# A change to a kernel

A Trainium2 kernel in raw Bass for eight cores. Each change is traced through the code before it is run; then its result is given, and at the end why.

## The inputs

From the reference program:

~~~python
kernel_name = 'mk_macaron_d1_jaxref_2048_daf3ff'
def setup_inputs(seed: int = 0):
    np.random.seed(seed)
    _w = jnp.asarray
    def _L0_attn_setup():
        import jax, jax.numpy as jnp
        import numpy as np
        HIDDEN = 2048
        NUM_HEADS = 16
        HEAD_DIM = 128
        BLOCK_SIZE = 64
        NUM_ACTIVE_BLOCKS = 4
        NEG_INF = -1e+30
        def _block_diagonal_additive_mask(seq_len: int) -> jnp.ndarray:
            bandwidth = NUM_ACTIVE_BLOCKS // 2
            bid = jnp.arange(seq_len) // BLOCK_SIZE
            active = jnp.abs(bid[:, None] - bid[None, :]) <= bandwidth
            return jnp.where(active, 0.0, NEG_INF).astype(jnp.float32)
        key = jax.random.key(seed)
        k0, k1, k2, k3, k4 = jax.random.split(key, 5)
        B, S = (2, 2048)
        scale = 1.0 / np.sqrt(HIDDEN)
        return {'hidden_states': jax.random.normal(k0, (B, S, HIDDEN), dtype=jnp.float32), 'Wq': jax.random.normal(k1, (HIDDEN, NUM_HEADS * HEAD_DIM), dtype=jnp.float32) * scale, 'Wk': jax.random.normal(k2, (HIDDEN, NUM_HEADS * HEAD_DIM), dtype=jnp.float32) * scale, 'Wv': jax.random.normal(k3, (HIDDEN, NUM_HEADS * HEAD_DIM), dtype=jnp.float32) * scale, 'Wo': jax.random.normal(k4, (NUM_HEADS * HEAD_DIM, HIDDEN), dtype=jnp.float32) * scale}
    _L0_attn_in = _L0_attn_setup()
    def _L0_ffn_setup():
        import jax, jax.numpy as jnp
        import numpy as np
        B, S, D, K, R = (4, 2048, 2048, 8, 64)
        key = jax.random.key(seed)
        ks = jax.random.split(key, 7)
        x = jax.random.normal(ks[0], (B, S, D), dtype=jnp.float32)
        U = jax.random.normal(ks[1], (K, D, R), dtype=jnp.float32) * 0.02
        V = jax.random.normal(ks[2], (K, R, D), dtype=jnp.float32) * 0.02
        W1 = jax.random.normal(ks[3], (D, D), dtype=jnp.float32) * 0.02
        b1 = jnp.zeros((D,), dtype=jnp.float32)
        W2 = jax.random.normal(ks[4], (D, K), dtype=jnp.float32) * 0.02
        b2 = jnp.zeros((K,), dtype=jnp.float32)
        return {'x': x, 'U': U, 'V': V, 'W1': W1, 'b1': b1, 'W2': W2, 'b2': b2}
    _L0_ffn_in = _L0_ffn_setup()
    _d = {
        "L0_attn_hidden_states": _L0_attn_in["hidden_states"],
        "L0_attn_Wq": _L0_attn_in["Wq"],
        "L0_attn_Wk": _L0_attn_in["Wk"],
        "L0_attn_Wv": _L0_attn_in["Wv"],
        "L0_attn_Wo": _L0_attn_in["Wo"],
        "L0_ffn_U": _L0_ffn_in["U"],
        "L0_ffn_V": _L0_ffn_in["V"],
        "L0_ffn_W1": _L0_ffn_in["W1"],
        "L0_ffn_b1": _L0_ffn_in["b1"],
        "L0_ffn_W2": _L0_ffn_in["W2"],
        "L0_ffn_b2": _L0_ffn_in["b2"],
    }
    _x0 = _d["L0_attn_hidden_states"]
    _d["L0_attn_hidden_states"] = jax.random.normal(jax.random.fold_in(jax.random.key(seed), 1), (4, 4096, 2048), dtype=_x0.dtype)
    del _x0
    return _d
~~~

## The kernel

This version passes the check below. Parts that the changes do not touch are left out, as marked.

~~~python
from collections import deque
from contextlib import ExitStack
import numpy as np
import ml_dtypes
import concourse.bass as bass
import concourse.mybir as mybir
from concourse.bass_utils import run_bass_kernel_spmd
F32 = mybir.dt.float32
BF16 = mybir.dt.bfloat16
AF = mybir.ActivationFunctionType
ALU = mybir.AluOpType
AX = mybir.AxisListType
BF = ml_dtypes.bfloat16
D = 2048
NT = 17
NQ = 16
NEG = -1.0e30
EPS = 1e-5
QSCALE = float(128 ** -0.5)
GROUPS = [(0, 3), (3, 2), (5, 3), (8, 3), (11, 3), (14, 3)]
QGROUPS = [(0, 3), (3, 2), (5, 3), (8, 3), (11, 3), (14, 2)]
NG = 6
GROUP_OF = {t: g for g, (a, n) in enumerate(GROUPS) for t in range(a, a + n)}
PAIRS = 8
class Signal:
    def __init__(self, h, name, known):
        self.h, self.name, self.n, self.at, self.known = h, name, 0, {}, known
    def mark(self, key, by=1):
        self.n += by
        self.at[key] = self.n
        return self.h, by
    def of(self, key):
        if self.known is None:
            return 1
        return self.known[self.name][key]
class Waiter:
    def __init__(self, e):
        self.e, self.seen = e, {}
    def wait_ge(self, sig, key):
        v = sig.of(key)
        if self.seen.get(sig.name, 0) < v:
            self.seen[sig.name] = v
            self.e.wait_ge(sig.h, v)
    def own(self, sig):
        if self.seen.get(sig.name, 0) < sig.n:
            self.seen[sig.name] = sig.n
            self.e.wait_ge(sig.h, sig.n)
def tiles(L, g):
    a, n = (GROUPS if L == "a" else QGROUPS)[g]
    return range(a, a + n)
def schedule():
    steps = []
    go = steps.append
    bank = {"at": 0, "of": 5, "last": [None] * 5}
    def r(evict):
        i = bank["at"]
        bank["at"] = (i + 1) % bank["of"]
        before, bank["last"][i] = bank["last"][i], evict
        return i, before
# ... lines 60 to 65 left out
    xslot = {}
    lg_late = {"a": None, "c": None}
    soft = set()
    soft_at = [None]
    def load_x(t, w1=None):
        s, before = xs.popleft()
        xslot[("a", t)] = s
        go(("load_x", t, s, before, w1))
    def ln_stats(k, L, ts, use):
        go(("ln_stats", k, L, tuple(ts), use))
    def ln_apply(k, L, i, t, use):
        n = xn[L]
        xn[L] = n + 1
        go(("ln_apply", k, L, i, t, use, n))
        return n
    def ln_turn(L, n, dst, g, w, i, t, use):
        for half in range(2):
            go(("ln_turn", L, n, half, dst, g, w, i, t, use, tb["n"]))
            tb["n"] += 1
    def w1(L, g, e):
        i, before = r(("act_h", (L, g, e)))
        s = hs[L]
        hs[L] += 1
        go(("w1", L, g, e, i, before))
        logits(L)
        go(("relu", L, g, e, i, s))
        lg_late[L] = (g, e, s)
    def logits(L):
        if lg_late[L] is not None:
            g, e, s = lg_late[L]
            lg_late[L] = None
            go(("logits", L, g, e, s, soft_at[0]))
    def softmax(L, g):
        soft.add((L, g))
        soft_at[0] = (L, g)
        go(("softmax", L, g))
# ... lines 102 to 105 left out
        def z(t, i):
            s = zs[L]
            zs[L] += 1
            go(("z", L, g, t, i, s))
            return s
        def zturn(t, s):
            k = zts[L]
            zts[L] += 1
            go(("zturn", L, g, t, s, tb["n"], k))
            tb["n"] += 1
            return k
# ... lines 117 to 136 left out
    def ln2_do(g, i):
        t = GROUPS[g][0] + i
        n = ln_apply(1, "a", i, t, "ln2")
        xs.append((xslot[("a", t)], t))
        return n
# ... lines 142 to 144 left out
        def begin():
            ln_stats(1, "a", tiles("a", g), "ln2")
            for i in range(min(2, n)):
                kept[i] = ln2_do(g, i)
        def one(i):
            def run():
                ln_turn("a", kept[i], "xn2s", g, n, i, GROUPS[g][0] + i, "ln2")
                if i == n - 1:
                    go(("store_xn2", g))
                if i == 0 and n == 3:
                    kept[2] = ln2_do(g, 2)
            return run
# ... lines 157 to 161 left out
        def begin():
            ln_stats(0, "a", tiles("a", g), "ln1")
            for i in range(min(2, n)):
                kept[i] = ln_apply(0, "a", i, a + i, "ln1")
        def one(i):
            def run():
                ln_turn("a", kept[i], "xnT", g, n, i, a + i, "ln1")
                if i == 0 and n == 3:
                    kept[2] = ln_apply(0, "a", 2, a + 2, "ln1")
            return run
# ... lines 172 to 207 left out
    for g in range(2, NG):
# ... lines 209 to 215 left out
            def more_x(g=g):
                for t in tiles("a", g + 1):
                    if ("a", t) not in xslot:
                        load_x(t)
# ... lines 220 to 230 left out
        for e in range(1, 16):
            w1("a", g, e)
            for f in hooks.pop(e, []):
                f()
        if g + 1 < NG:
            vu("a", g, lambda: w1("a", g + 1, 0))
        else:
            go(("load_xn2T", 4, 15))
            vu("a", g, lambda: logits("a"))
    begin, turns = ln2_part(NG - 1)
    begin()
    events = {}
    slot = [0]
    bank["of"] = 4
    bank["at"] %= 4
    tb["first"]["attention"] = tb["n"]
    units = [0]
    def between():
        for f in events.pop(slot[0], []):
            f()
        slot[0] += 1
    def start_unit(k, pr, t):
        u = units[0]
        units[0] += 1
        events.setdefault(k + 6, []).append(lambda: go(("store_o", u, pr, t)))
        events.setdefault(k + 4, []).append(lambda: go(("values", u, pr, t)))
        events.setdefault(k, []).append(lambda: go(("scores", u, pr, t)))
    ready_after = [(0, 2), (2, 4), (4, 7), (7, 10), (10, 13), (13, 16)]
    for pr in range(PAIRS):
        for g in range(NG):
            work = [("k", 0), ("k", 1), ("q", 0), ("q", 1)]
            work += [("v", k) for k in range(GROUPS[g][1])]
            for n, (kind, k) in enumerate(work):
                i, before = r(("dve_q" if kind == "q" else "act_kv", (kind, pr, g, k)))
                go(("proj", kind, pr, g, k, i, before))
                if pr == 0 and g == 0:
                    if n >= 4:
                        turns[n - 4]()
                    if n == 6:
                        go(("mask",))
                        go(("slabs", 1))
                        go(("load_xn2T", 5, None))
                if n == 0 and g == 0:
                    if 0 < pr < PAIRS - 1:
                        go(("slabs", pr + 1))
                    elif pr == PAIRS - 1:
                        go(("load_wo", 0))
                between()
            for i, t in enumerate(range(*ready_after[g])):
                start_unit(slot[0] + 2 * i, pr, t)
            if pr == PAIRS - 1 and g in (1, 2, 4):
                go(("load_wo", {1: 1, 2: 2, 4: 3}[g]))
    xc_free = deque([(0, "proj", PAIRS - 2, 5), (1, "proj", PAIRS - 1, 4)])
    xc_free.extend((s, "proj", PAIRS - 1, 5) for s in (2, 3, 4, 5, 6))
    loaded = set()
    def load_x1(t):
        s, *before = xc_free.popleft()
        xslot[("c", t)] = s
        loaded.add(t)
        go(("load_x1", t, s, tuple(before)))
    def wo(t, cg):
        i, before = r(("dve_x2", (t, cg)))
        go(("wo", t, cg, i, before))
    def store_x2(t):
        go(("store_x2", t))
        xc_free.append((xslot[("c", t)], "x2", t))
    for g in (0, 1):
        go(("load_o", g))
    for t in range(0, 5):
        load_x1(t)
    for cg in range(4):
        for t in range(3):
            wo(t, cg)
            between()
    while events:
        between()
    xc_free.append((7, "attention"))
    go(("load_w1c", 0))
    for t in range(3):
        store_x2(t)
    last = 11
    for t in range(3, last):
        for cg in range(4):
            g = GROUP_OF[t]
            a, n = QGROUPS[g]
            if cg == 0 and t == a:
                go(("load_o", g + 1))
                for q in tiles("c", g + 1):
                    if q not in loaded and len(xc_free):
                        load_x1(q)
            if cg == 0:
                for q in range(t + 1, min(t + 5, NQ)):
                    if q not in loaded and len(xc_free):
                        load_x1(q)
            wo(t, cg)
# ... lines 326 to 340 left out
    where = {4: 0, 5: 1, 0: 0, 1: 1, 2: 0, 3: 1}
    def load_x2(t):
        s, *before = xc_free.popleft()
        xslot[("c", t)] = s
        go(("load_x2", t, s, tuple(before)))
# ... lines 346 to 349 left out
        def begin():
            ln_stats(0, "c", tiles("c", g), "ln3")
            for i in range(min(2, n)):
                kept[i] = ln_apply(0, "c", i, a + i, "ln3")
        def one(i):
            def run():
                ln_turn("c", kept[i], "xnT", g, n, i, a + i, "ln3")
                if i == 0 and n == 3:
                    kept[2] = ln_apply(0, "c", 2, a + 2, "ln3")
            return run
# ... lines 360 to 405 left out
def emit(known):
    nc = bass.Bass("TRN2", target_bir_lowering=False)
    steps, xslot, where, tb_first, n_units = schedule()
    dx = nc.dram_tensor("x", [NT * 128, D], F32, kind="ExternalInput")
    dw1 = nc.dram_tensor("w1", [D, D], F32, kind="ExternalInput")
    dwq = nc.dram_tensor("wq", [D, D], F32, kind="ExternalInput")
    dwk = nc.dram_tensor("wk", [D, D], F32, kind="ExternalInput")
    dwv = nc.dram_tensor("wv", [D, D], F32, kind="ExternalInput")
    dwo = nc.dram_tensor("wo", [D, D], F32, kind="ExternalInput")
    dvf = nc.dram_tensor("vflat", [D, 512], F32, kind="ExternalInput")
    duf = nc.dram_tensor("uflat", [512, D], F32, kind="ExternalInput")
    dw2 = nc.dram_tensor("w2p", [128, 128], F32, kind="ExternalInput")
    db1 = nc.dram_tensor("b1t", [128, 16], F32, kind="ExternalInput")
    db2 = nc.dram_tensor("b2b", [128, 8], F32, kind="ExternalInput")
    didb = nc.dram_tensor("d_idb", [128, 128], BF16, kind="ExternalInput")
    dy = nc.dram_tensor("y", [NQ * 128, D], F32, kind="ExternalOutput")
    x1d = nc.dram_tensor("x1d", [NQ * 128, D], F32, kind="Internal")
    x2d = nc.dram_tensor("x2d", [NQ * 128, D], F32, kind="Internal")
    xn2d = nc.dram_tensor("xn2d", [128, 16 * NT * 128], BF16, kind="Internal")
    od = nc.dram_tensor("od", [NQ * 128, D], BF16, kind="Internal")
    ctx = ExitStack()
    base = (nc.sbuf_base + 31) // 32 * 32
    def at(name, off, cols, dt):
        return nc.alloc_sbuf_tensor_at(name, [128, cols], dt, offset=base + off)
    def psum(name, cols):
        return ctx.enter_context(nc.psum_tensor(name, [128, cols], F32))
    sigs = {}
    def S(name):
        if name not in sigs:
            sigs[name] = Signal(ctx.enter_context(nc.semaphore(name)), name, known)
        return sigs[name]
    def view(t, off, *dims):
        return bass.AP(t, off, [[t.ap().ap[0][0], 128], *[list(d) for d in dims]])
    W1a = [at(f"W1a{s}", 16384 * s, 8192, BF16) for s in range(4)]
    Va = at("Va", 65536, 8192, BF16)
    Ua = at("Ua", 81920, 8192, BF16)
    Xa = [at(f"Xa{s}", 98304 + 8192 * s, D, F32) for s in range(7)]
    xnTa = [at(f"xnTa{s}", 155648 + 12288 * s, 16 * 384, BF16) for s in range(2)]
    xn2s = at("xn2s", 180224, 16 * 384, BF16)
    xna = [at(f"xna{s}", 192512 + 4096 * s, D, BF16) for s in range(2)]
    hTa = [at(f"hTa{s}", 200704 + 768 * s, 384, BF16) for s in range(3)]
    zta = [at(f"zta{s}", 203008 + 1024 * s, 512, BF16) for s in range(2)]
    zTa = [at(f"zTa{s}", 205056 + 1024 * s, 512, BF16) for s in range(3)]
    xoff = [0, 12288, 20480, 32768, 45056, 57344]
    xn2T = [at(f"xn2T{g}", xoff[g], 16 * 128 * GROUPS[g][1], BF16) for g in range(NG)]
    P = [at(f"P{s}", 73728 + 1536 * s, 768, BF16) for s in range(3)]
    PT = [at(f"PT{s}", 78336 + 1536 * s, 768, BF16) for s in range(3)]
    ost = [at(f"ost{s}", 82944 + 512 * s, 256, BF16) for s in range(4)]
    slab = [122880, 98304]
    wS = {(n, s): at(f"w{n}S{s}", slab[s] + 8192 * j, 4096, BF16)
          for j, n in enumerate("kqv") for s in range(2)}
    kqv = [147456, 173056]
    Kb = [at(f"Kb{s}", kqv[s], 2 * NT * 128, BF16) for s in range(2)]
    Vb = [at(f"Vb{s}", kqv[s] + 8704, NT * 256, BF16) for s in range(2)]
    Qb = [at(f"Qb{s}", kqv[s] + 17408, 2 * NQ * 128, BF16) for s in range(2)]
    woff = [122880, 0, 16384, 32768]
    Wo = [at(f"Wo{s}", woff[s], 8192, BF16) for s in range(4)]
    Ob = [at(f"Ob{s}", 147456 + 12288 * s, 16 * 384, BF16) for s in range(2)]
    xcoff = [139264, 49152, 57344, 98304, 106496, 114688, 65536, 90112]
    Xc = [at(f"Xc{i}", o, D, F32) for i, o in enumerate(xcoff)]
    W1c = [at(f"W1c{s}", o, 8192, BF16) for s, o in enumerate((73728, 122880, 0, 16384))]
    Vc = at("Vc", 147456, 8192, BF16)
# ... lines 468 to 474 left out
    def tiny(name, cols, dt):
        size = cols * (4 if dt == F32 else 2)
        t = at(name, small[0], cols, dt)
        small[0] += (size + 31) // 32 * 32
        return t
# ... lines 480 to 491 left out
    R = [psum(f"R{i}", 512) for i in range(5)]
# ... lines 493 to 495 left out
    X = {"a": Xa, "c": Xc}
    W1 = {"a": W1a, "c": W1c}
    V = {"a": Va, "c": Vc}
    U = {"a": Ua, "c": Uc}
    xnT = {"a": xnTa, "c": xnTc}
    xnb = {"a": xna, "c": xnc}
    hT = {"a": hTa, "c": hTc}
    zt = {"a": zta, "c": ztc}
    zTb = {"a": zTa, "c": zTc}
    def xbuf(L, t):
        return X[L][xslot[(L, t)]]
    def xnt(L, g):
        return xnT[L][g % 2] if L == "a" else xnT[L][where[g]]
    def w_cols(dram, col0, width):
        n = dram.shape[1]
        return bass.AP(dram, col0, [[n, 128], [128 * n, 16], [1, width]])
    def w_rows(dram, row0):
        return bass.AP(dram, row0 * D, [[D, 128], [128 * D, 4], [1, D]])
    def wcol(t, off, width):
        return view(t, off, (512, 16), (1, width))
    def unit(t):
        j0 = 1 if t == 0 else 0
        return j0, j0 * 128, 384 - j0 * 128
    last_unit = {}
    unit_of = {}
    for st in steps:
        if st[0] == "scores":
            last_unit[st[2]] = st[1]
            unit_of[(st[2], st[3])] = st[1]
    last_v = {"a": {}, "c": {}}
    for st in steps:
        if st[0] == "v":
            last_v[st[1]][st[2]] = (st[1], st[2], st[3])
    soft_order = {L: [st[2] for st in steps if st[0] == "softmax" and st[1] == L] for L in "ac"}
    def o_stores(t):
        u = unit_of[(PAIRS - 1, t)]
        return [(f"o_stored{v % 4}", v) for v in range(u - 3, u + 1)]
    before_c = {0: 4, 1: 5, 2: 0, 3: 1}
    def w1_key(e):
        return ("lo" if e % 4 < 2 else "hi", e // 4)
    def sync(e):
        sp = Waiter(e)
        for st in steps:
            kind = st[0]
            if kind == "load_x":
                _, t, s, before, w1 = st
                if before is not None:
                    sp.wait_ge(S("dve_xn"), ("ln2", before))
                    if before < NQ:
                        sp.wait_ge(S(f"x1_stored{s}"), before)
                if w1 is not None:
                    sp.wait_ge(S("w1_loaded_a" + ("lo0" if w1 == 0 else "lo1")), w1)
                e.dma_start(Xa[s][:, :], dx[t * 128:(t + 1) * 128, :]).then_inc(
                    *S(f"x_loaded{s}").mark(t, 16))
            elif kind == "store" and st[1] == "a":
                t = st[2]
                if t < NQ:
                    sp.wait_ge(S("dve_u"), ("a", t, 3))
                    s = xslot[("a", t)]
                    e.dma_start(x1d[t * 128:(t + 1) * 128, :], Xa[s][:, :]).then_inc(
                        *S(f"x1_stored{s}").mark(t, 16))
            elif kind == "store_xn2":
                g = st[1]
                a, n = GROUPS[g]
                sp.wait_ge(S("act_turned"), ("ln2", a + n - 1, 1))
                e.dma_start(bass.AP(xn2d, a * 128, [[16 * NT * 128, 128], [NT * 128, 16],
                                                    [1, n * 128]]),
                            view(xn2s, 0, (n * 128, 16), (1, n * 128))).then_inc(
                    *S(f"xn2_stored{g}").mark(g, 16))
            elif kind == "load_xn2T":
                _, g, after = st
                a, n = GROUPS[g]
                if after is None:
                    sp.wait_ge(S("pe_v"), last_v["a"][NG - 1])
                    sp.wait_ge(S("pe_w1"), ("a", NG - 1, 15))
                else:
                    sp.wait_ge(S("pe_w1"), ("a", NG - 1, after))
                sp.wait_ge(S(f"xn2_stored{g}"), g)
                e.dma_start(view(xn2T[g], 0, (n * 128, 16), (1, n * 128)),
                            bass.AP(xn2d, a * 128, [[16 * NT * 128, 128], [NT * 128, 16],
                                                    [1, n * 128]])).then_inc(
                    *S(f"xn2T_loaded{g}").mark(g, 16))
            elif kind == "scores":
                _, u, pr, t = st
                sp.wait_ge(S("act_p"), (u, 1))
                if u >= 3:
                    sp.wait_ge(S("pe_o"), u - 3)
                e.dma_start_transpose(view(PT[u % 3], 0, (128, 6), (1, 128)),
                                      P[u % 3][:, :]).then_inc(
                    *S(f"p_turned{u % 3}").mark(u, 16))
            elif kind == "store_o":
                _, u, pr, t = st
                sp.wait_ge(S("dve_o"), u)
                e.dma_start(od[t * 128:(t + 1) * 128, pr * 256:(pr + 1) * 256],
                            ost[u % 4][:, :]).then_inc(*S(f"o_stored{u % 4}").mark(u, 16))
            elif kind in ("load_x1", "load_x2"):
                _, t, s, before = st
                if before[0] == "proj":
                    sp.wait_ge(S("pe_proj"), before[1:])
                elif before[0] == "attention":
                    sp.wait_ge(S("pe_o"), n_units - 1)
                    for name, u in o_stores(NQ - 1):
                        sp.wait_ge(S(name), u)
                elif before[0] == "x2":
                    sp.wait_ge(S(f"x2_stored{s}"), before[1])
                else:
                    sp.wait_ge(S(f"y_stored{s}"), before[1])
                src = x1d if kind == "load_x1" else x2d
                if kind == "load_x1":
                    sp.wait_ge(S(f"x1_stored{xslot[('a', t)]}"), t)
                else:
                    sp.wait_ge(S(f"x2_stored{x2_slot[t]}"), t)
                e.dma_start(Xc[s][:, :], src[t * 128:(t + 1) * 128, :]).then_inc(
                    *S(f"xc_loaded{s}").mark((kind, t), 16))
            elif kind == "load_o":
                g = st[1]
                a, n = QGROUPS[g]
                if g < 2:
                    sp.wait_ge(S("pe_o"), last_unit[PAIRS - 2])
                else:
                    sp.wait_ge(S("pe_wo"), (sum(QGROUPS[g - 2]) - 1, 3))
                for name, u in o_stores(a + n - 1):
                    sp.wait_ge(S(name), u)
                for i in range(n):
                    e.dma_start_transpose(
# ... lines 621 to 623 left out
            elif kind == "store_x2":
                t = st[1]
                s = x2_slot[t]
                sp.wait_ge(S("dve_x2"), (t, 3))
                e.dma_start(x2d[t * 128:(t + 1) * 128, :], Xc[s][:, :]).then_inc(
                    *S(f"x2_stored{s}").mark(t, 16))
            elif kind == "store":
                t = st[2]
                s = xslot[("c", t)]
                sp.wait_ge(S("dve_u"), ("c", t, 3))
                e.dma_start(dy[t * 128:(t + 1) * 128, :], Xc[s][:, :]).then_inc(
                    *S(f"y_stored{s}").mark(t, 16))
        for t in range(NQ):
            sp.wait_ge(S(f"y_stored{xslot[('c', t)]}"), t)
    def gpsimd(e):
        gp = Waiter(e)
        for st in steps:
            kind = st[0]
            if kind == "weights_a":
# ... lines 643 to 650 left out
                e.dma_start(wcol(Va, 0, 512), w_cols(dvf, 0, 512)).then_inc(
                    *S("v_loaded_a").mark(0, 16))
                e.dma_start(view(Ua, 0, (D, 4), (1, D)), w_rows(duf, 0)).then_inc(
                    *S("u_loaded_a").mark(0, 16))
            elif kind == "slabs":
                pr = st[1]
                s = pr % 2
                if pr < 2:
                    for t in ((10, 11, 12) if pr == 0 else (14, 15, 16)):
                        if t < NQ:
                            gp.wait_ge(S(f"x1_stored{xslot[('a', t)]}"), t)
                        gp.wait_ge(S("dve_xn"), ("ln2", t))
                else:
                    gp.wait_ge(S("pe_proj"), (pr - 2, NG - 1))
                for n, src in (("k", dwk), ("q", dwq), ("v", dwv)):
                    e.dma_start(view(wS[(n, s)], 0, (256, 16), (1, 256)),
                                w_cols(src, pr * 256, 256)).then_inc(
                        *S(f"slab_{n}{s}").mark(pr, 16))
            elif kind == "load_wo":
                cg = st[1]
                gp.wait_ge(S("pe_proj"), (PAIRS - 2, 5) if cg == 0 else
                           (PAIRS - 1, {1: 1, 2: 2, 3: 4}[cg]))
                e.dma_start(wcol(Wo[cg], 0, 512), w_cols(dwo, cg * 512, 512)).then_inc(
                    *S(f"wo_loaded{cg}").mark(cg, 16))
            elif kind == "load_w1c":
                s = st[1]
                if s == 0:
                    gp.wait_ge(S("pe_o"), n_units - 1)
                    for name, u in o_stores(NQ - 1):
                        gp.wait_ge(S(name), u)
                else:
                    gp.wait_ge(S("pe_wo"), (NQ - 1, s - 1))
                e.dma_start(wcol(W1c[s], 0, 512), w_cols(dw1, s * 512, 512)).then_inc(
                    *S(f"w1_loaded_clo{s}").mark(s, 16))
            elif kind == "weights_c":
                gp.wait_ge(S("pe_wo"), (NQ - 1, 3))
                e.dma_start(wcol(Vc, 0, 512), w_cols(dvf, 0, 512)).then_inc(
                    *S("v_loaded_c").mark(0, 16))
                e.dma_start(view(Uc, 0, (D, 4), (1, D)), w_rows(duf, 0)).then_inc(
                    *S("u_loaded_c").mark(0, 16))
    def tensor(e):
        pe = Waiter(e)
        def turn_bank(n):
            if n == tb_first["last"] or n == tb_first["last"] + 1:
                pe.wait_ge(S("act_p"), (n_units - 1, 1))
            elif n >= 2:
                pe.wait_ge(S("act_turned"), ("n", n - 2))
            pe.wait_ge(S("const_idb"), 0)
        for st in steps:
# ... lines 700 to 712 left out
            elif kind == "w1":
# ... lines 714 to 723 left out
                for c in range(16):
                    ins = e.matmul(R[i][:, 0:w],
                                   W1[L][e1 // 4][:, c * 512 + (e1 % 4) * 128:
                                                  c * 512 + (e1 % 4 + 1) * 128],
                                   src[:, c * w:(c + 1) * w], start=(c == 0), stop=(c == 15))
                ins.then_inc(*S("pe_w1").mark((L, g, e1)))
            elif kind == "logits":
                _, L, g, e1, s, softmax_before = st
# ... lines 732 to 746 left out
            elif kind == "v":
# ... lines 748 to 752 left out
                for c in range(16):
                    ins = e.matmul(R[i][:, :], src[:, c * w + t * 128: c * w + (t + 1) * 128],
                                   V[L][:, c * 512:(c + 1) * 512], start=(c == 0), stop=(c == 15))
                ins.then_inc(*S("pe_v").mark((L, g, t)))
            elif kind == "zturn":
                _, L, g, t, s, n, k = st
# ... lines 759 to 777 left out
            elif kind == "proj":
# ... lines 779 to 783 left out
                pe.wait_ge(S(f"slab_{pk}{s}"), pr)
                pe.wait_ge(S(f"xn2T_loaded{g}"), g)
                pe.wait_ge(S(before[0]), before[1])
                ws = wS[(pk, s)]
                for c in range(16):
# ... lines 789 to 793 left out
                    else:
                        ins = e.matmul(R[i][:, 0:w],
                                       ws[:, c * 256 + k * 128: c * 256 + (k + 1) * 128],
                                       xn2T[g][:, c * sw: c * sw + w],
                                       start=(c == 0), stop=(c == 15))
                ins.then_inc(*S("pe_proj").mark((pk, pr, g, k)))
                S("pe_proj").at[(pr, g)] = S("pe_proj").n
            elif kind == "scores":
# ... lines 802 to 810 left out
                for h in range(2):
                    qo = h * NQ * 128 + t * 128
                    ko = h * NT * 128 + (t - 1) * 128
                    lo = max(c0, 64)
                    e.matmul(pS[:, h * 512 + lo: h * 512 + 320], Qb[s][:, qo:qo + 128],
                             Kb[s][:, ko + lo: ko + 320], start=True, stop=True)
                    if t:
                        e.matmul(pS[0:64, h * 512: h * 512 + 64], Qb[s][:, qo:qo + 64],
                                 Kb[s][:, ko: ko + 64], start=True, stop=True)
                    ins = e.matmul(pS[64:128, h * 512 + 320: h * 512 + 384],
                                   Qb[s][:, qo + 64:qo + 128],
                                   Kb[s][:, ko + 320: ko + 384], start=True, stop=True)
                ins.then_inc(*S("pe_s").mark(u))
            elif kind == "values":
                _, u, pr, t = st
                s = pr % 2
                j0, c0, w = unit(t)
                g = GROUP_OF[t + 1]
                pe.wait_ge(S(f"p_turned{u % 3}"), u)
                pe.wait_ge(S("dve_o") if u else S("dve_u"), u - 1 if u else o_bank_before)
                pe.wait_ge(S("act_kv"), ("v", pr, g, GROUPS[g][1] - 1))
                for h in range(2):
                    for j in range(j0, 3):
                        o = (t - 1 + j) * 256 + h * 128
                        ins = e.matmul(R[4][:, h * 128:(h + 1) * 128],
                                       PT[u % 3][:, (h * 3 + j) * 128:(h * 3 + j + 1) * 128],
                                       Vb[s][:, o:o + 128], start=(j == j0), stop=(j == 2))
                ins.then_inc(*S("pe_o").mark(u))
            elif kind == "wo":
                _, t, cg, i, before = st
                g = GROUP_OF[t]
                a, n = QGROUPS[g]
                w = n * 128
                pe.wait_ge(S(f"wo_loaded{cg}"), cg)
                pe.wait_ge(S(f"o_loaded{g % 2}{t - a}"), (g, t - a))
                pe.wait_ge(S(before[0]), before[1])
                for h in range(16):
                    ins = e.matmul(R[i][:, :],
# ... lines 849 to 852 left out
    def vector(e):
        dve = Waiter(e)
        for st in steps:
            kind = st[0]
            if kind == "ln_stats":
# ... lines 858 to 861 left out
                for i, t in enumerate(ts):
                    if use == "ln1":
                        dve.wait_ge(S(f"x_loaded{xslot[(L, t)]}"), t)
                    elif use == "ln3" and ("load_x2", t) in x2_again:
                        dve.wait_ge(S(f"xc_loaded{xslot[(L, t)]}"), ("load_x2", t))
                    elif use == "ln3":
                        dve.wait_ge(S("dve_x2"), (t, 3))
# ... lines 869 to 876 left out
                dve.own(ch)
                e.tensor_scalar_add(sd[:, 0:n], view(mv, 1, (2, n)), EPS).then_inc(
                    *S("dve_var").mark((use, ts[0])))
                dve.wait_ge(S("act_root"), (use, ts[0]))
# ... lines 881 to 889 left out
            elif kind == "softmax":
# ... lines 891 to 896 left out
                def three(t, off=0):
                    return view(t, off, (8, n), (1, 8))
                def wide(off):
                    return view(smb, off, (1, n), (0, 8))
                dve.wait_ge(S("pe_lg"), (L, g, 15))
                dve.wait_ge(S("const_b2"), 0)
                e.tensor_add(three(lgb), three(pL, col), view(B2b, 0, (0, n), (1, 8))).then_inc(
                    *S("dve_logits").mark((L, g)))
                dve.own(S("dve_logits"))
                e.tensor_reduce(m, three(lgb), AX.X, ALU.max).then_inc(*ch.mark("at"))
# ... lines 907 to 910 left out
                e.tensor_reduce(s, three(exb), AX.X, ALU.add).then_inc(*ch.mark("at"))
# ... lines 912 to 916 left out
            elif kind == "z":
                _, L, g, t, i, s = st
                dve.wait_ge(S("pe_v"), (L, g, t))
                dve.wait_ge(S("dve_soft"), (L, g))
                if s >= 2:
                    dve.wait_ge(S("pe_turned"), ("z", L, s - 2))
                elif L == "c":
                    dve.wait_ge(S("pe_turned"), ("xn", "c", 1, 1))
                e.tensor_mul(view(zt[L][s % 2], 0, (64, 8), (1, 64)),
                             view(R[i], 0, (64, 8), (1, 64)),
                             view(alb[g % 2], t * 8, (1, 8), (0, 64))).then_inc(
                    *S("dve_z").mark((L, g, t)))
            elif kind == "u":
                _, L, g, t, cg, k, i, before = st
                dve.wait_ge(S("pe_u"), (L, t, cg))
                xs = xbuf(L, t)[:, cg * 512:(cg + 1) * 512]
                e.tensor_add(xs, xs, R[i][:, :]).then_inc(*S("dve_u").mark((L, t, cg)))
            elif kind == "mask":
                n = tb_first["attention"] + 5
                dve.wait_ge(S("act_turned"), ("n", n))
                for q in range(4):
                    h, half = q // 2, q % 2
                    lo = h * 512 + (320 if half == 0 else 0)
                    e.memset(pS[64 * half:64 * half + 64, lo:lo + 64], NEG).then_inc(
                        *S("dve_mask").mark(q))
                for b in range(3):
                    e.memset(P[b][:, :], 0.0).then_inc(*S("dve_mask").mark(("P", b)))
            elif kind == "proj" and st[1] == "q":
                _, pk, pr, g, k, i, before = st
                a, n = QGROUPS[g]
                o = k * NQ * 128 + a * 128
                w = n * 128
                dve.wait_ge(S("pe_proj"), (pk, pr, g, k))
                e.tensor_scalar_mul(Qb[pr % 2][:, o:o + w], R[i][:, 0:w], QSCALE).then_inc(
                    *S("dve_q").mark((pk, pr, g, k)))
            elif kind == "scores":
                _, u, pr, t = st
                j0, c0, w = unit(t)
                a = att[u % 8]
                dve.wait_ge(S("pe_s"), u)
                e.reduce_max(a[:, 0:2], view(pS, c0, (512, 2), (1, w)), AX.X, negate=True).then_inc(
                    *S("dve_max").mark(u))
            elif kind == "values":
                _, u, pr, t = st
                a = att[u % 8]
                dve.wait_ge(S("act_p"), (u, 1))
                e.reciprocal(a[:, 4:6], a[:, 2:4]).then_inc(*S("dve_rs").mark(u))
                dve.wait_ge(S("pe_o"), u)
                if u >= 4:
                    dve.wait_ge(S(f"o_stored{u % 4}"), u - 4)
                dve.own(S("dve_rs"))
                e.tensor_mul(view(ost[u % 4], 0, (128, 2), (1, 128)),
                             view(R[4], 0, (128, 2), (1, 128)),
                             view(a, 4, (1, 2), (0, 128))).then_inc(*S("dve_o").mark(u))
            elif kind == "wo":
                _, t, cg, i, before = st
                s = x2_slot[t]
                xs = Xc[s][:, cg * 512:(cg + 1) * 512]
                dve.wait_ge(S(f"xc_loaded{s}"), ("load_x1", t))
                dve.wait_ge(S("pe_wo"), (t, cg))
                e.tensor_add(xs, xs, R[i][:, :]).then_inc(*S("dve_x2").mark((t, cg)))
    def scalar(e):
        act = Waiter(e)
        for name, dst, src in (("b1", b1T, db1), ("b2", B2b, db2), ("idb", idb, didb)):
            e.dma_start(dst[:, :], src[:, :]).then_inc(*S("const_" + name).mark(0, 16))
        for st in steps:
            kind = st[0]
            if kind == "ln_stats":
                _, k, L, ts, use = st
                n = len(ts)
                act.wait_ge(S("dve_var"), (use, ts[0]))
                e.activation(sdb[k][:, 3:3 + n], sdb[k][:, 0:n], AF.Sqrt).then_inc(
                    *S("act_root").mark((use, ts[0])))
            elif kind == "ln_turn":
                _, L, xn, half, dst, g, w, i, t, use, n = st
                act.wait_ge(S("pe_turned"), n)
                if dst == "xnT":
                    out = xnt(L, g)
                    if L == "a" and g >= 2:
                        act.wait_ge(S("pe_v"), last_v["a"][g - 2])
                    if L == "c" and g in before_c:
                        act.wait_ge(S("pe_v"), last_v["c"][before_c[g]])
                else:
                    out = xn2s
                    if g:
                        act.wait_ge(S(f"xn2_stored{g - 1}"), g - 1)
                e.copy(view(out, half * 8 * 128 * w + i * 128, (128 * w, 8), (1, 128)),
                       view(pT, (n % 2) * 1024, (128, 8), (1, 128))).then_inc(
                    *S("act_turned").mark(("n", n)))
                S("act_turned").at[(use, t, half)] = S("act_turned").n
            elif kind == "relu":
                _, L, g, e1, i, s = st
                w = len(tiles(L, g)) * 128
                act.wait_ge(S("pe_w1"), (L, g, e1))
                act.wait_ge(S("const_b1"), 0)
                if s >= 3:
                    act.wait_ge(S("pe_lg"), ("h", L, s - 3))
                e.activation(hT[L][s % 3][:, 0:w], R[i][:, 0:w], AF.Relu,
                             bias=b1T[:, e1:e1 + 1]).then_inc(*S("act_h").mark((L, g, e1)))
            elif kind == "softmax":
                _, L, g = st
                n = len(tiles(L, g))
                act.wait_ge(S("dve_shift"), (L, g))
                e.activation(exb[:, 0:8 * n], lgb[:, 0:8 * n], AF.Exp).then_inc(
                    *S("act_soft").mark((L, g)))
            elif kind == "zturn":
                _, L, g, t, s, n, k = st
                act.wait_ge(S("pe_turned"), n)
                if k >= 3:
                    act.wait_ge(S("pe_u"), ("zT", L, k - 3))
                e.copy(zTb[L][k % 3][:, :], pT[:, (n % 2) * 1024: (n % 2) * 1024 + 512]).then_inc(
                    *S("act_turned").mark(("n", n)))
                S("act_turned").at[("z", L, k)] = S("act_turned").n
            elif kind == "proj" and st[1] != "q":
                _, pk, pr, g, k, i, before = st
                a, n = GROUPS[g]
                w = n * 128
                act.wait_ge(S("pe_proj"), (pk, pr, g, k))
                if pk == "k":
                    if pr == 0:
                        act.wait_ge(S(f"x1_stored{xslot[('a', 13)]}"), 13)
                        act.wait_ge(S("dve_xn"), ("ln2", 13))
                    else:
                        act.wait_ge(S("xn2_stored5"), 5)
                    o = k * NT * 128 + a * 128
                    e.copy(Kb[pr % 2][:, o:o + w], R[i][:, 0:w]).then_inc(
                        *S("act_kv").mark((pk, pr, g, k)))
                else:
                    t = a + k
                    e.copy(Vb[pr % 2][:, t * 256:(t + 1) * 256], R[i][:, 0:256]).then_inc(
                        *S("act_kv").mark((pk, pr, g, k)))
            elif kind == "scores":
                _, u, pr, t = st
                j0, c0, w = unit(t)
                a = att[u % 8]
                act.wait_ge(S("dve_max"), u)
                if u >= 3:
                    act.wait_ge(S(f"p_turned{u % 3}"), u - 3)
                else:
                    act.wait_ge(S("dve_mask"), ("P", u))
                for h in range(2):
                    e.activation(P[u % 3][:, h * 384 + c0:(h + 1) * 384],
                                 pS[:, h * 512 + c0: h * 512 + 384], AF.Exp, bias=a[:, h:h + 1],
                                 accum_out=a[:, 2 + h:3 + h]).then_inc(*S("act_p").mark((u, h)))
    x2_slot = {}
    x2_again = set()
    for st in steps:
        if st[0] == "load_x1":
            x2_slot[st[1]] = st[2]
        elif st[0] == "load_x2":
            x2_again.add(("load_x2", st[1]))
    o_bank_before = None
    for st in steps:
        if st[0] == "u" and st[1] == "a" and st[6] == 4:
            o_bank_before = ("a", st[3], st[4])
    with nc.Block() as blk:
# ... lines 1073 to 1079 left out
def build_nc():
    known = emit(None)[1]
    return emit(known)[0]
def _host_inputs(L0_attn_hidden_states, L0_attn_Wq, L0_attn_Wk, L0_attn_Wv,
# ... lines 1084 to 1091 left out
    U = np.asarray(L0_ffn_U, dtype=np.float32)
    V = np.asarray(L0_ffn_V, dtype=np.float32)
# ... lines 1094 to 1112 left out
_NC_CACHE = {}
def kernel(**inputs):
    in_maps = _host_inputs(**inputs)
    if "nc" not in _NC_CACHE:
        _NC_CACHE["nc"] = build_nc()
    nc = _NC_CACHE["nc"]
    res = run_bass_kernel_spmd(nc, in_maps, core_ids=list(range(8)))
    y = np.empty((4, 4096, D), dtype=np.float32)
    for core in range(8):
        b, half = core // 2, core % 2
        part = res.results[core]["y"]
        y[b, half * 2048:(half + 1) * 2048] = part if half == 0 else part[::-1]
    return y
~~~

## The check

Each version is built for the chip and then run in the instruction-level simulator with its race detector on. The run must end, and the outputs must be finite and agree with the reference within bounds. A version can fail by a data race, a semaphore race, a deadlock, NaN or inf, wrong values, a read of memory that it has not written, or a refusal by the build. The simulator fills memory that was never written with NaN and refuses most reads of bytes that still belong to an earlier tile.

## Change 1, to the kernel above

~~~diff
--- before.py
+++ after.py
@@ -22,6 +22,8 @@
 NG = 6
 GROUP_OF = {t: g for g, (a, n) in enumerate(GROUPS) for t in range(a, a + n)}
 PAIRS = 8
+LAG = 8
+NP = 6
 class Signal:
     def __init__(self, h, name, known):
         self.h, self.name, self.n, self.at, self.known = h, name, 0, {}, known
@@ -252,8 +254,8 @@
     def start_unit(k, pr, t):
         u = units[0]
         units[0] += 1
-        events.setdefault(k + 6, []).append(lambda: go(("store_o", u, pr, t)))
-        events.setdefault(k + 4, []).append(lambda: go(("values", u, pr, t)))
+        events.setdefault(k + LAG + 2, []).append(lambda: go(("store_o", u, pr, t)))
+        events.setdefault(k + LAG, []).append(lambda: go(("values", u, pr, t)))
         events.setdefault(k, []).append(lambda: go(("scores", u, pr, t)))
     ready_after = [(0, 2), (2, 4), (4, 7), (7, 10), (10, 13), (13, 16)]
     for pr in range(PAIRS):
@@ -280,6 +282,8 @@
                 start_unit(slot[0] + 2 * i, pr, t)
             if pr == PAIRS - 1 and g in (1, 2, 4):
                 go(("load_wo", {1: 1, 2: 2, 4: 3}[g]))
+            if pr == PAIRS - 1 and g in (4, 5):
+                go(("load_o", g - 4))
     xc_free = deque([(0, "proj", PAIRS - 2, 5), (1, "proj", PAIRS - 1, 4)])
     xc_free.extend((s, "proj", PAIRS - 1, 5) for s in (2, 3, 4, 5, 6))
     loaded = set()
@@ -294,8 +298,6 @@
     def store_x2(t):
         go(("store_x2", t))
         xc_free.append((xslot[("c", t)], "x2", t))
-    for g in (0, 1):
-        go(("load_o", g))
     for t in range(0, 5):
         load_x1(t)
     for cg in range(4):
@@ -448,9 +450,9 @@
     zTa = [at(f"zTa{s}", 205056 + 1024 * s, 512, BF16) for s in range(3)]
     xoff = [0, 12288, 20480, 32768, 45056, 57344]
     xn2T = [at(f"xn2T{g}", xoff[g], 16 * 128 * GROUPS[g][1], BF16) for g in range(NG)]
-    P = [at(f"P{s}", 73728 + 1536 * s, 768, BF16) for s in range(3)]
-    PT = [at(f"PT{s}", 78336 + 1536 * s, 768, BF16) for s in range(3)]
-    ost = [at(f"ost{s}", 82944 + 512 * s, 256, BF16) for s in range(4)]
+    P = [at(f"P{s}", 73728 + 1536 * s, 768, BF16) for s in range(NP)]
+    PT = [at(f"PT{s}", 82944 + 1536 * s, 768, BF16) for s in range(NP)]
+    ost = [at(f"ost{s}", 92160 + 512 * s, 256, BF16) for s in range(4)]
     slab = [122880, 98304]
     wS = {(n, s): at(f"w{n}S{s}", slab[s] + 8192 * j, 4096, BF16)
           for j, n in enumerate("kqv") for s in range(2)}
@@ -511,6 +513,9 @@
         return bass.AP(dram, col0, [[n, 128], [128 * n, 16], [1, width]])
     def w_rows(dram, row0):
         return bass.AP(dram, row0 * D, [[D, 128], [128 * D, 4], [1, D]])
+    def xn2_rows(g):
+        a, n = GROUPS[g]
+        return bass.AP(xn2d, a * 128, [[16 * NT * 128, 128], [NT * 128, 16], [1, n * 128]])
     def wcol(t, off, width):
         return view(t, off, (512, 16), (1, width))
     def unit(t):
@@ -562,33 +567,27 @@
                                                     [1, n * 128]]),
                             view(xn2s, 0, (n * 128, 16), (1, n * 128))).then_inc(
                     *S(f"xn2_stored{g}").mark(g, 16))
-            elif kind == "load_xn2T":
+            elif kind == "load_xn2T" and st[2] is not None:
                 _, g, after = st
                 a, n = GROUPS[g]
-                if after is None:
-                    sp.wait_ge(S("pe_v"), last_v["a"][NG - 1])
-                    sp.wait_ge(S("pe_w1"), ("a", NG - 1, 15))
-                else:
-                    sp.wait_ge(S("pe_w1"), ("a", NG - 1, after))
+                sp.wait_ge(S("pe_w1"), ("a", NG - 1, after))
                 sp.wait_ge(S(f"xn2_stored{g}"), g)
                 e.dma_start(view(xn2T[g], 0, (n * 128, 16), (1, n * 128)),
-                            bass.AP(xn2d, a * 128, [[16 * NT * 128, 128], [NT * 128, 16],
-                                                    [1, n * 128]])).then_inc(
-                    *S(f"xn2T_loaded{g}").mark(g, 16))
+                            xn2_rows(g)).then_inc(*S(f"xn2T_loaded{g}").mark(g, 16))
             elif kind == "scores":
                 _, u, pr, t = st
                 sp.wait_ge(S("act_p"), (u, 1))
-                if u >= 3:
-                    sp.wait_ge(S("pe_o"), u - 3)
-                e.dma_start_transpose(view(PT[u % 3], 0, (128, 6), (1, 128)),
-                                      P[u % 3][:, :]).then_inc(
-                    *S(f"p_turned{u % 3}").mark(u, 16))
+                if u >= NP:
+                    sp.wait_ge(S("pe_o"), u - NP)
+                e.dma_start_transpose(view(PT[u % NP], 0, (128, 6), (1, 128)),
+                                      P[u % NP][:, :]).then_inc(
+                    *S(f"p_turned{u % NP}").mark(u, 16))
             elif kind == "store_o":
                 _, u, pr, t = st
                 sp.wait_ge(S("dve_o"), u)
                 e.dma_start(od[t * 128:(t + 1) * 128, pr * 256:(pr + 1) * 256],
                             ost[u % 4][:, :]).then_inc(*S(f"o_stored{u % 4}").mark(u, 16))
-            elif kind in ("load_x1", "load_x2"):
+            elif kind == "load_x2" or kind == "load_x1" and st[1] >= 5:
                 _, t, s, before = st
                 if before[0] == "proj":
                     sp.wait_ge(S("pe_proj"), before[1:])
@@ -666,6 +665,20 @@
                     e.dma_start(view(wS[(n, s)], 0, (256, 16), (1, 256)),
                                 w_cols(src, pr * 256, 256)).then_inc(
                         *S(f"slab_{n}{s}").mark(pr, 16))
+            elif kind == "load_xn2T" and st[2] is None:
+                g = st[1]
+                n = GROUPS[g][1]
+                gp.wait_ge(S("pe_v"), last_v["a"][NG - 1])
+                gp.wait_ge(S("pe_w1"), ("a", NG - 1, 15))
+                gp.wait_ge(S(f"xn2_stored{g}"), g)
+                e.dma_start(view(xn2T[g], 0, (n * 128, 16), (1, n * 128)),
+                            xn2_rows(g)).then_inc(*S(f"xn2T_loaded{g}").mark(g, 16))
+            elif kind == "load_x1" and st[1] < 5:
+                _, t, s, before = st
+                gp.wait_ge(S("pe_proj"), before[1:])
+                gp.wait_ge(S(f"x1_stored{xslot[('a', t)]}"), t)
+                e.dma_start(Xc[s][:, :], x1d[t * 128:(t + 1) * 128, :]).then_inc(
+                    *S(f"xc_loaded{s}").mark((kind, t), 16))
             elif kind == "load_wo":
                 cg = st[1]
                 gp.wait_ge(S("pe_proj"), (PAIRS - 2, 5) if cg == 0 else
@@ -826,14 +839,14 @@
                 s = pr % 2
                 j0, c0, w = unit(t)
                 g = GROUP_OF[t + 1]
-                pe.wait_ge(S(f"p_turned{u % 3}"), u)
+                pe.wait_ge(S(f"p_turned{u % NP}"), u)
                 pe.wait_ge(S("dve_o") if u else S("dve_u"), u - 1 if u else o_bank_before)
                 pe.wait_ge(S("act_kv"), ("v", pr, g, GROUPS[g][1] - 1))
                 for h in range(2):
                     for j in range(j0, 3):
                         o = (t - 1 + j) * 256 + h * 128
                         ins = e.matmul(R[4][:, h * 128:(h + 1) * 128],
-                                       PT[u % 3][:, (h * 3 + j) * 128:(h * 3 + j + 1) * 128],
+                                       PT[u % NP][:, (h * 3 + j) * 128:(h * 3 + j + 1) * 128],
                                        Vb[s][:, o:o + 128], start=(j == j0), stop=(j == 2))
                 ins.then_inc(*S("pe_o").mark(u))
             elif kind == "wo":
@@ -939,7 +952,7 @@
                     lo = h * 512 + (320 if half == 0 else 0)
                     e.memset(pS[64 * half:64 * half + 64, lo:lo + 64], NEG).then_inc(
                         *S("dve_mask").mark(q))
-                for b in range(3):
+                for b in range(NP):
                     e.memset(P[b][:, :], 0.0).then_inc(*S("dve_mask").mark(("P", b)))
             elif kind == "proj" and st[1] == "q":
                 _, pk, pr, g, k, i, before = st
@@ -1050,12 +1063,12 @@
                 j0, c0, w = unit(t)
                 a = att[u % 8]
                 act.wait_ge(S("dve_max"), u)
-                if u >= 3:
-                    act.wait_ge(S(f"p_turned{u % 3}"), u - 3)
+                if u >= NP:
+                    act.wait_ge(S(f"p_turned{u % NP}"), u - NP)
                 else:
                     act.wait_ge(S("dve_mask"), ("P", u))
                 for h in range(2):
-                    e.activation(P[u % 3][:, h * 384 + c0:(h + 1) * 384],
+                    e.activation(P[u % NP][:, h * 384 + c0:(h + 1) * 384],
                                  pS[:, h * 512 + c0: h * 512 + 384], AF.Exp, bias=a[:, h:h + 1],
                                  accum_out=a[:, 2 + h:3 + h]).then_inc(*S("act_p").mark((u, h)))
     x2_slot = {}
~~~

### Trace

1. Hunks in order.
- Constants `LAG = 8` and `NP = 6` are added.
- `start_unit`: "values" moves from slot k+4 to k+8, and "store_o" from k+6 to k+10.
- `load_o` 0 and 1 move into pair 7, after g=4 and g=5. The old `for g in (0, 1)` loop goes.
- P, PT and ost: six P at 73728..82944, six PT at 82944..92160, four ost at 92160..94208.
- A helper `xn2_rows` is added.
- sync keeps `load_xn2T` only with a non-None `after`. It keeps `load_x1` only for t >= 5, and `load_x2`.
- gpsimd gains `load_xn2T` 5 (after None) and `load_x1` for t < 5, the latter marking `xc_loaded{s}`.
- sync, PE and ACT rotate P, PT and `p_turned` modulo 6, and DVE memsets all six P.

2. New P/PT/ost bytes. Va is 65536..81920 and Ua is 81920..98304, so P[5] (81408..82944), all PT and all ost lie over Va or Ua. Does anything order the phase-a reads first? The P memsets come in DVE's "mask" step. Earlier in DVE's program every "u" step runs `dve.wait_ge(S("pe_u"), (L, t, cg))`, so the matmuls reading Ua are finished; those of Va feed them. PT writes wait for `act_p`, which for u < 6 follows `dve_mask` ("P", u), and keys 0 to 5 all exist through `for b in range(NP)`. ost is written by DVE itself. xn2T[5] ends at 69632, below P. Slab 1 starts at 98304, above 94208. These are clear of each other.

3. Phase-c overlays. W1c[0] (73728..90112) and Xc[7] (90112..98304) now cover P, PT and ost. `load_w1c` 0 waits `pe_o` n_units-1 and `o_stores(NQ - 1)`, and slot 7's load takes the "attention" branch with the same waits. The last `pe_o` implies that every transpose has read P. The four last stores cover the four ost slots. This closes.

4. Lag against rotation. A pair has 7+6+7+7+7+7 = 41 slots. From base b, scores fall at b+7, 9, 13, 15, 20, 22, 24, 27, 29, 31, 34, 36, 38, 41, 43, 45, then 48 for the next pair. Spacing is at least 2, so at most four units sit between scores and values. Sync's wait `pe_o` u-6 refers to values at k(u-6)+8, at most k(u)-4: already issued on PE. `att[u % 8]` is reused at scores u, after values u-8 in DVE order. Ost waits `o_stored{u % 4}` u-4, whose store is at k(u-4)+10 while values u is at k(u)+8, at least k(u-4)+16. For pair pr, t=15 the values are at b+53, while pair pr+2 rewrites Vb from b+82, behind PE's own order. No stall follows.

5. `load_o` early. In pair 7, `load_o` 0 comes after slot b+33 has fired. It needs `o_stores(2)`: t=2 has scores at b+13 and its store at b+23. `load_o` 1 comes after b+40 and needs t=4, scores b+20 and store b+30. Both are issued earlier on sync. Ob covers 147456..172032, over pair-parity-0 Kb, Vb and Qb; `pe_o` of `last_unit[PAIRS - 2]` frees them, and pair 7 uses buffers from 173056. Both transpose kinds remain on sync's stream, so the rule in the Trainium skill's "DMA: Bandwidth & Descriptors" against two transposing streams is not touched.

6. `load_xn2T` 5 on gpsimd. It keeps the waits `pe_v`, `pe_w1` and `xn2_stored5`. It follows "slabs" 1 in the step list, whose waits are on ln2 tiles up to 16. The store of xn2 group 5 is issued by sync from the `turns` steps, with no dependency on this load or later gpsimd work. `xn2T_loaded5` has one mark. It is a bf16 to bf16 copy, legal on that queue. This one is fine.

7. `load_x1` 0 to 4 on gpsimd: bytes. Slots 0..4 have "proj" keys, so `gp.wait_ge(S("pe_proj"), before[1:])` is right, and `x1_stored` is waited. They follow `load_wo` and precede `load_w1c` 0. Bytes and order hold.

8. `load_x1` 0 to 4: the semaphore value. `mark` does `self.n += by; self.at[key] = self.n` on a Signal shared by all engine functions, so a key's threshold depends on the order in which Python runs the engine bodies. Before, every mark of `xc_loaded{s}` was made in `sync`, in step order. Now slot 0 is marked in two functions. Is slot 0 loaded again by sync? The deque begins 0..6: tiles 0..4 take slots 0..4. Slot 7 is appended, then 0, 1, 2 by `store_x2`. At t=3, `tiles("c", 2)` gives 5, 6, 7 slots 5, 6, 7. At t=4, q reaches 8, which takes slot 0 with `before` = ("x2", 0). So yes, in `sync`.

9. Values if `sync` is traced before `gpsimd`, the order in which they are defined: ("load_x1", 8) gets 16 on `xc_loaded0`, any later `load_x2` in that slot gets more, and ("load_x1", 0), marked afterwards in `gpsimd`, gets at least 32. `known` from `emit(None)` stores exactly these numbers, and the second `emit` repeats the order.

10. Run of that case. DVE at wo (0, 0) executes `dve.wait_ge(S(f"xc_loaded{s}"), ("load_x1", t))` with s=0: at least 32. The gpsimd load of tile 0 raises it to 16. The next increment is sync's load of tile 8, which waits `x2_stored0` for tile 0. That store waits `dve_x2` (0, 3), behind DVE's blocked wait. The cycle is closed. No sync increment on slot 0 can occur before it, so no mistaken pass of the wait comes first. Slots 1 and 2 have the same shape.

11. The lines that register the five functions with `nc.Block()` are left out. If `gpsimd` were traced first, tile 0 would get 16 and tile 8 would get 32, in step with run time, and the increments would be ordered through `x2_stored`. In the printed code no other signal is marked by two engines, so the passing version reveals nothing about the order.

12. Weighing: layout, lag and early `load_o` all close. The fault found is the split numbering of `xc_loaded0..2`; with the bodies traced in their defined order it hangs on every schedule, at the first output-projection add. The forecast is a deadlock, with the hidden registration order as the remaining doubt.

Verdict before the run: it deadlocks (chance of passing: 27 in 100).

### Result

The version deadlocked.

~~~text
DeadlockException: Deadlock detected!
simulate(): machine quiescent with 5 timeline(s) still parked — deadlock:
  Core 0: ACT waits for DVE, DVE waits for SP, SP waits for ACT.
  Core 0: ACT is stuck at I-2527 (EventSemaphore, just before kernel.py:1071): dve_max (Sem190) is 125 and must be >= 126. DVE I-4766 (TensorReduce, kernel.py:970) would add 1, but comes 4 instructions after I-4762, where DVE is stuck; 2 more instructions would add to it.
  Core 0: DVE is stuck at I-4762 (EventSemaphore, just before kernel.py:990): xc_loaded0 (Sem159) is 16 and must be >= 64. SP I-928 (DMACopy, kernel.py:607) would add 16, but comes 46 instructions after I-882, where SP is stuck; 2 more instructions would add to it.
  Core 0: SP is stuck at I-882 (EventSemaphore, just before kernel.py:582): act_p (Sem131) is 250 and must be >= 252. ACT I-2529 (Activation, kernel.py:1071) would add 1, but comes 2 instructions after I-2527, where ACT is stuck; 5 more instructions would add to it.
  Core 0: PE is stuck at I-16116 (EventSemaphore, just before kernel.py:828): act_p (Sem131) is 250 and must be >= 252. ACT I-2529 (Activation, kernel.py:1071) would add 1, but comes 2 instructions after I-2527, where ACT is stuck; 5 more instructions would add to it.
  Core 0: PL is stuck at I-20167 (EventSemaphore, just after kernel.py:680): pe_o (Sem142) is 123 and must be >= 128. PE I-16148 (Matmult, kernel.py:848) would add 1, but comes 32 instructions after I-16116, where PE is stuck; 4 more instructions would add to it.
~~~

## Trying a fix

Steps 8 to 10 found this fault. DVE stands at wo (0, 0): `xc_loaded0` is 16, tile 0's only increment, against 64, because `sync` marked three loads first. SP's I-928 cannot precede DVE's adds. Slots 0 to 4 need semaphores that only `gpsimd` marks.

~~~diff
--- before.py
+++ after.py
@@ -679,5 +679,5 @@
                 gp.wait_ge(S(f"x1_stored{xslot[('a', t)]}"), t)
                 e.dma_start(Xc[s][:, :], x1d[t * 128:(t + 1) * 128, :]).then_inc(
-                    *S(f"xc_loaded{s}").mark((kind, t), 16))
+                    *S(f"xc_early{s}").mark((kind, t), 16))
             elif kind == "load_wo":
                 cg = st[1]
@@ -986,5 +986,5 @@
                 s = x2_slot[t]
                 xs = Xc[s][:, cg * 512:(cg + 1) * 512]
-                dve.wait_ge(S(f"xc_loaded{s}"), ("load_x1", t))
+                dve.wait_ge(S(f"xc_early{s}" if t < 5 else f"xc_loaded{s}"), ("load_x1", t))
                 dve.wait_ge(S("pe_wo"), (t, cg))
                 e.tensor_add(xs, xs, R[i][:, :]).then_inc(*S("dve_x2").mark((t, cg)))
~~~

Each early load now takes its own semaphore to 16, and DVE waits for that 16. `xc_loaded0` to `xc_loaded7` are marked in `sync` alone, so their numbers follow its issue order. Reloads still wait for `x2_stored`, which follows DVE's adds. Five semaphores are added; the numbers in the message leave room below 256. The main doubt is a race in the early `load_o` or the new overlays that the deadlock hid, though those waits close on paper. Chance of passing: 88 in 100.

The patched version passed the check.

The pass confirms separate semaphores for the five Pool loads, and that the patched version has no fault the simulator detects; it was not run on a chip. It cures the fault, adds no order and keeps the whole change, at five more semaphores. The forecast's "leave room below 256" overreads the message, whose highest number is Sem190, not a total. No other printed Signal is marked by two bodies. By step 11, tracing `gpsimd` before `sync` would number tiles 0 and 8 in run-time order too. Whether `sync` reloads slots 3 and 4 at all rests on left-out lines; the patch covers them either way.

## Why change 1 failed

`mark` numbers a key by Python call order: `self.n += by` and `self.at[key] = self.n`. In general that number is the semaphore's count just after the key's increment only where the calls run in the order of the increments on the device. Elsewhere a wait can pass too early, or also wait for later increments, which hangs if those depend on the waiter. The rule comes from the code. Before the change `sync` made every `xc_loaded` mark, in its own issue order.

A chip would hang too: the waits are real instructions, and the Trainium skill's "Debugging Trainium Hangs" lists unsatisfiable semaphore waits as a cause.

The trace in hindsight. The trace forecast the deadlock, by the real cause; steps 8 to 10 decided it. Step 9's "at least 32" is a true bound. Step 10 closes the cycle through `x2_stored0`; SP actually parked earlier, at the scores of unit 125 (112 + tile 13), which step 4's list puts at slot b+41, right after wo (0, 0).

Step 4 is false in "rewrites Vb from b+82": the first four items are k, k, q, q, so the first Vb write belongs to slot b+86. The conclusion is unharmed. Step 12's "xc_loaded0..2" names only the slots whose reload the printed lines show; it does not clear slots 3 and 4.

Step 9's hang rested on the left-out registration under `nc.Block()`, the doubt that steps 11 and 12 kept open. The result settles it: `sync` is traced before `gpsimd`.

The failing version also misnumbered tile 8, though the run never got there. Its key was 16, which tile 0's load alone meets, and `Waiter`, having seen a larger count, would emit no wait for it. The patched version mends this as well, since DVE's first wait on `xc_loaded0` is now for a count that `sync` numbered. Its pass supports the layout, lag and early `load_o` findings as far as the simulator goes.

To carry over. When a DMA moves to another queue in a kernel that numbers semaphore thresholds while tracing engine bodies, check whether its Signal is still marked by one body only, and compare the trace order of the marks with their run-time order.
